# A change to a kernel

A Trainium2 kernel in raw Bass. Each change is traced through the code before it is run; then its result is given, and at the end why.

## The inputs

From the reference program:

~~~python
kernel_name = 'mk_recurrent_d1_jaxref_r8_c8ed87'
_drawn_inputs = setup_inputs
def setup_inputs(seed: int=0):
    np.random.seed(seed)
    _w = jnp.asarray
    def _L0_attn_setup():
        import jax, jax.numpy as jnp
        import numpy as np
        EMBED = 512
        H = 32
        KV = 8
        D = EMBED // H
        REP = H // KV
        def _rope(t, cos, sin):
            t = t.reshape(*t.shape[:-1], 2, D // 2)
            t1, t2 = (t[..., 0, :], t[..., 1, :])
            return jnp.concatenate([t1 * cos - t2 * sin, t1 * sin + t2 * cos], axis=-1)
        key = jax.random.key(seed)
        ks = jax.random.split(key, 7)
        B, S = (1, 256)
        x = jax.random.normal(ks[0], (B, S, EMBED), dtype=jnp.float32)
        wq = jax.random.normal(ks[1], (EMBED, EMBED), dtype=jnp.float32) * 0.02
        bq = jax.random.normal(ks[2], (EMBED,), dtype=jnp.float32) * 0.02
        wk = jax.random.normal(ks[3], (EMBED, KV * D), dtype=jnp.float32) * 0.02
        bk = jax.random.normal(ks[4], (KV * D,), dtype=jnp.float32) * 0.02
        wv = jax.random.normal(ks[5], (EMBED, KV * D), dtype=jnp.float32) * 0.02
        bv = jax.random.normal(ks[6], (KV * D,), dtype=jnp.float32) * 0.02
        return {'x': x, 'wq': wq, 'bq': bq, 'wk': wk, 'bk': bk, 'wv': wv, 'bv': bv}
    _L0_attn_in = _L0_attn_setup()
    def _L0_ffn_setup():
        import jax, jax.numpy as jnp
        import numpy as np
        C_CLAMP = 0.5
        EPS = 1e-06
        key = jax.random.key(seed)
        ks = jax.random.split(key, 6)
        B_, S, D, O, R, E = (4, 256, 512, 512, 16, 8)
        x = jax.random.normal(ks[0], (B_, S, D), dtype=jnp.float32)
        W = jax.random.normal(ks[1], (O, D), dtype=jnp.float32) * (1.0 / np.sqrt(D))
        b = jax.random.normal(ks[2], (O,), dtype=jnp.float32) * 0.01
        A = jax.random.normal(ks[3], (E, D, R), dtype=jnp.float32) * (1.0 / np.sqrt(D))
        Bm = jax.random.normal(ks[4], (E, R, O), dtype=jnp.float32) * (1.0 / np.sqrt(R))
        p_scores = jax.random.uniform(ks[5], (E,), dtype=jnp.float32)
        return {'x': x, 'W': W, 'b': b, 'A': A, 'B': Bm, 'p_scores': p_scores}
    _L0_ffn_in = _L0_ffn_setup()
    _d = {'L0_attn_x': _L0_attn_in['x'], 'L0_attn_wq': _L0_attn_in['wq'], 'L0_attn_bq': _L0_attn_in['bq'], 'L0_attn_wk': _L0_attn_in['wk'], 'L0_attn_bk': _L0_attn_in['bk'], 'L0_attn_wv': _L0_attn_in['wv'], 'L0_attn_bv': _L0_attn_in['bv'], 'L0_ffn_W': _L0_ffn_in['W'], 'L0_ffn_b': _L0_ffn_in['b'], 'L0_ffn_A': _L0_ffn_in['A'], 'L0_ffn_B': _L0_ffn_in['B'], 'L0_ffn_p_scores': _L0_ffn_in['p_scores']}
    _x0 = _d['L0_attn_x']
    _d['L0_attn_x'] = jax.random.normal(jax.random.fold_in(jax.random.key(seed), 1), (1, 1024, 512), dtype=_x0.dtype)
    del _x0
    return _d
def setup_inputs(seed=0):
    import zlib
    import numpy as np
    out = dict(_drawn_inputs(seed))
    spreads = {}
    factors = {'L0_attn_wq': 8.0,
     'L0_attn_bq': 8.0,
     'L0_attn_wk': 8.0,
     'L0_attn_bk': 8.0,
     'L0_attn_wv': 4.183,
     'L0_ffn_W': 2.852,
     'L0_ffn_b': 25.559,
     'L0_ffn_A': 5.79,
     'L0_ffn_B': 5.755,
     'L0_ffn_p_scores': 8.0,
     'L0_attn_bv': 4.493}
    for name, (base, spread) in spreads.items():
        noise = np.random.default_rng([zlib.crc32(name.encode()), seed]).standard_normal(out[name].shape)
        drawn = base * np.exp(spread * noise) if base else spread * noise
        out[name] = jnp.asarray(drawn.astype(out[name].dtype))
    for name, factor in factors.items():
        out[name] = (out[name] * factor).astype(out[name].dtype)
    return out
~~~

## The kernel

This version passes the check below. Parts that the changes do not touch are left out, as marked.

~~~python
from contextlib import ExitStack
import numpy as np
import concourse.bass as bass
from concourse import mybir
from concourse.alu_op_type import AluOpType as ALU
F32 = mybir.dt.float32
BF16 = mybir.dt.bfloat16
F32R = mybir.dt.float32r
ACT = mybir.ActivationFunctionType
AX = mybir.AxisListType
P = 128
S = 1024
E = 512
H, KV = 32, 8
D = E // H
REP = H // KV
NT = S // P
NE = E // P
HALF = S // 2
TH = NT // 2
CHUNKS = H // KV
RANK = 128
PARTS, PART_BUFS, FIRST = 2, 3, 3
Q_SLOTS = (0, 0, 1)
K_SLOTS = (0, 1, 0)
ROWS = 64
KR = D * len(Q_SLOTS)
KM = KR + 2
SLOT_DMAS = 2 * len(Q_SLOTS)
VC = 32
PB = 4
ROW_ORDER = [j // 2 + (D // 2) * (j % 2) for j in range(D)]
PARTNER = [i ^ 4 for i in range(32)]
C_CLAMP, EPS_LN, EPS_M = 0.5, 1e-5, 1e-6
PJ = ([("xT", t, "act") for t in range(4)]
      + [("k", 0, "dve"), ("xT", 4, "act"), ("xT", 5, "act"), ("q", (0, 0), "dve"), ("xT", 6, "act"), ("xT", 7, "act"),
         ("k", 1, "dve"), ("q", (0, 1), "dve")]
# ... lines 38 to 46 stand in the diff
        PJ += [("m", _i, "act")] + ([("m", _i + 1, "act")] if _i == 2 else [])
    PJ += [(_kind, _i, "act" if (_kind, _i) == ("u", 1) else "dve")]
    if (_kind, _i) == ("z", 0):
        PJ += [("max0", 0, "act")]
PJ_AT = {(kind, i): n for n, (kind, i, _) in enumerate(PJ)}
def emptied(n):
    who = PJ[n][2]
    return who, sum(w == who for _, _, w in PJ[:n + 1])
ST_PER, SM_PER = 66, 66
MAX1_AT, MAX0_AT = 9, 41
OUT1_AT, OUT0_AT = 18, 50
LOWEST = -3.0e38
BURST, LAG = 3, 2
BURSTS = -(-REP * NT // BURST)
BLOCKS = 2 + 3 * (NT - 2) // 2
CUTS = ((0, 0, 384), (0, 384, HALF), (1, 0, 256), (1, 256, HALF))
assert BLOCKS == BURSTS
def st_score(g, s, h):
    i = 4 * s + h
    return ST_PER * g + i + (i >= MAX1_AT) + (i >= MAX0_AT)
def st_max1(g):
    return ST_PER * g + MAX1_AT
def st_max0(g):
    return ST_PER * g + MAX0_AT + 1
def block_parts(b):
    if b in (0, BLOCKS - 1):
        return [(0 if b == 0 else NT - 1, 0, HALF)]
    two, third = (b - 1) // 3, (b - 1) % 3
    return [(1 + 2 * two + kt, a, z) for kt, a, z in ((CUTS[0],), CUTS[1:3], CUTS[3:])[third]]
def blocks_through(g, s):
    kt = s % NT
    return 2 * BLOCKS * g + BLOCKS * (s // NT) + (1 + (3 * kt + 1) // 2 if kt < NT - 1 else BLOCKS)
def sm_base(g):
    return 64 + SM_PER * g
def sm_score(g, j):
    return sm_base(g) + j + (1 if j >= OUT1_AT else 0) + (1 if j >= OUT0_AT else 0)
def sm_out1(g):
    return sm_base(g) + OUT1_AT
def sm_out0(g):
    return sm_base(g) + OUT0_AT + 1
LAST = KV - 1
PAIRED = (0, 2, 1, 3)
LAST_RING, LAST_MAX1 = 4, 8
BANK_C, BANK_Z, BANK_M = 2, (3, 0), 1
LAST_BANK_M = (4, "out1", 5, 6, "out0", 7, "tail")
SPLITS = {4: ((0, 1), (2,)), 5: ((3, 4), ()), 6: ((5, 6), (7, 8, 9))}
PIECE_U, PIECE_B = 2 * NE, 2 * NE + 1
PART_PAIRS = ((0, 0), (0, 1), (1, 0))
LATE_UNITS = {0: [(4, 0), (4, 1), (4, 2)], 1: [(4, 3), (4, NE), (5, 0)], 2: [(5, 1), (5, 2), (5, 3)],
              3: [(5, NE), (6, 0), (6, 1)], 4: [(6, 2), (6, 3), (6, NE)], 5: [(7, 0), (7, 1), (7, 2)],
              6: [(7, 3), (7, NE)]}
def last_score(s, k):
    i = 4 * s + k
    return i + (i >= LAST_MAX1)
def last_values(s):
    return 2 * BLOCKS * LAST + (s // 2 + 1 if s < 2 * NT - 2 else s - NT + 2)
def build(nc, x, wq, wk, wv, biases, bv, wT, b, A, B, p_sc, cosT, sinT, ident, identb, ones, out):
    ctx = ExitStack()
    with ctx:
        def sb(name, shape, dt=F32):
            return ctx.enter_context(nc.sbuf_tensor(name, shape, dt))
        def sem(name):
            return ctx.enter_context(nc.semaphore(name))
        with nc.sbuf_tensor("x_high_parts", [P, 2 * NE * HALF], F32R) as x_high_parts:
            pass
        x_sb = sb("x_sb", [P, NT, E])
        n_parts = PART_BUFS * PARTS * HALF
        wq_at = 2 * S + 4 * HALF
        with nc.sbuf_tensor("in_front_of_wq", [P, wq_at], F32):
            with nc.sbuf_tensor("wq_high", [P, NE, E], F32R) as wq_high:
                pass
        arena = sb("arena", [P, n_parts + 2 * HALF * 2 + NE * E + 2 * S])
        probs = arena[:, 0:PB * REP * HALF].rearrange("p (b h n) -> p b h n", b=PB, h=REP)
        def piece(start, *shape):
            letters = "abcd"[:len(shape)]
            return arena[:, start:start + int(np.prod(shape))].rearrange(
                f"p ({' '.join(letters)}) -> p {' '.join(letters)}", **dict(zip(letters, shape)))
# ... lines 124 to 270 left out
        halves = [(kind, i) for kind, i, _ in PJ if kind in "kq"]
# ... lines 272 to 294 left out
        def _(sp):
# ... lines 296 to 318 left out
            def low_rows():
                for n in (0, *range(2, len(halves))):
# ... lines 321 to 332 left out
            first_rows(halves.index(("q", (0, 0))), 0)
            for n, (kind, i) in enumerate(halves):
# ... lines 335 to 338 left out
                if n == len(halves) - 2:
# ... lines 340 to 400 left out
        def _(pool):
# ... lines 402 to 438 left out
                pool.wait_ge(sin_mul, n + 1)
                pool.tensor_tensor(rotated_at(n), rotated_at(n), swp[:, n % 2, :], ALU.add).then_inc(rotated, 1)
            def low_part(n):
                pool.wait_ge(part1, n + 1)
                pool.tensor_tensor(part(n, 1), rotated_at(n), part(n, 0).bitcast(F32),
                                   ALU.subtract).then_inc(part2, 1)
            def low_of_tokens(hh):
                pool.wait_ge(x_high_done, hh + 1)
                for c in range(NE):
                    pool.tensor_tensor(x_low[:, hh, c, :], xT[:, hh, c, :], x_high[:, hh, c, :].bitcast(F32),
                                       ALU.subtract).then_inc((x_low0_done, x_low1_done)[hh], 1)
            def maxima(half, count, filled, emptied_by):
                if count <= 2:
                    pool.wait_ge(sm_free, filled)
                else:
                    pool.wait_ge(max_both, filled)
                if emptied_by is not None:
                    pool.wait_ge(*emptied_by)
                pool.tensor_tensor(maxp[:, half, 0:16], row_top[:, half, :], consts[:, 3:4].broadcast_to((P, 16)),
                                   ALU.add).then_inc(max_hi, 1)
                pool.wait_ge(max_hi, count)
                pool.tensor_tensor(maxp[:, half, 16:32], row_top[:, half, :], maxp[:, half, 0:16],
                                   ALU.subtract).then_inc(max_parts, 1)
            rope_sum(0)
            for n in range(len(halves) - 2):
                low_part(n)
                if (halves[n]) == ("k", 1):
                    pool.tensor_tensor(difference, rotated_at(0), rotated_at(n), ALU.subtract).then_inc(diff_done, 1)
                if halves[n] == ("q", (0, 1)):
                    pool.wait_ge(pj_full, PJ_AT["rows of d", 0] + 1)
                    pool.wait_ge(wq_put, 2 * CHUNKS)
                    low_columns(2)
                    low_columns(3)
                    pool.wait_ge(a_high_done, 1)
                    pool.tensor_tensor(a_low[:, :, :], A_sb[:, :, :], a_high.bitcast(F32),
                                       ALU.subtract).then_inc(a_low_done, 1)
                    pool.wait_ge(pj_full, PJ_AT["q", (1, 0)] + 1)
                    low_of_tokens(0)
                if halves[n] == ("q", (1, 0)):
                    pool.wait_ge(pj_full, PJ_AT["q", (1, 1)] + 1)
                    low_of_tokens(1)
                if halves[n] == ("q", (1, 1)):
                    for k, c in enumerate((0, 1)):
                        pool.wait_ge(wT_high_done, 3 + k)
                        pool.tensor_tensor(by_columns(wT_low_parts[:, c, :]), by_columns(wT_sb[:, c, :]),
                                           wT_high(c).bitcast(F32), ALU.subtract).then_inc(wT_low_pool, 1)
                    pool.wait_ge(b_high_done, 1)
                    pool.tensor_tensor(b_low[:, :], B_sb[:, :], b_high[:, :].bitcast(F32),
                                       ALU.subtract).then_inc(b_low_done, 1)
                if halves[n] == ("q", (2, 0)):
                    maxima(0, 1, 32, None)
                if n < len(halves) - 3:
                    rope_sum(n + 1)
                if (halves[n]) == ("k", 1):
                    pool.wait_ge(diff_hi, 1)
                    pool.tensor_tensor(difference_part(1), difference, difference_part(0).bitcast(F32),
                                       ALU.subtract).then_inc(diff_lo, 1)
            def split(n):
                rope_sum(n)
                low_part(n)
            def gamma(t):
                pool.wait_ge(norm_done, 2 * t + (3 if t == 2 else 2))
                pool.tensor_tensor(gam[:, t, :], norms[:, t, :], consts[:, 1:2].broadcast_to((P, 2)),
                                   ALU.pow).then_inc(pow_step, 1)
                pool.wait_ge(pow_step, 4 * t + 1)
                pool.tensor_scalar(gam[:, t, 1:2], gam[:, t, 1:2], EPS_M, None, ALU.add).then_inc(pow_step, 1)
                pool.wait_ge(pow_step, 4 * t + 2)
                pool.tensor_tensor(gam[:, t, 1:2], gam[:, t, 1:2], consts[:, 2:3], ALU.pow).then_inc(pow_step, 1)
                pool.wait_ge(pow_step, 4 * t + 3)
                pool.tensor_tensor(gam[:, t, 0:1], gam[:, t, 0:1], gam[:, t, 1:2], ALU.mult).then_inc(pow_step, 1)
                pool.wait_ge(pow_step, 4 * t + 4)
                pool.tensor_scalar(gam[:, t, 0:1], gam[:, t, 0:1], C_CLAMP, 1.0, ALU.mult,
                                   ALU.min).then_inc(gamma_done, 1)
            def group_values(g):
                cols = slice(g * D, (g + 1) * D)
                if g >= 2:
                    pool.wait_ge(pv_done, 2 * BLOCKS * (g - 1))
                pool.tensor_tensor(vg[:, g % 2, :, 0:D], v_sb[:, :, cols],
                                   bv_sb[:, cols].unsqueeze(1).broadcast_to((P, NT, D)), ALU.add).then_inc(v_ready, 1)
            gamma(0)
            split(len(halves) - 2)
            gamma(1)
            split(len(halves) - 1)
            pool.wait_ge(pj_dve, emptied(PJ_AT["v", 1])[1])
            pool.wait_ge(bv_in, 16)
            group_values(0)
            maxima(1, 2, 64, None)
            def first_sum(t):
                pool.wait_ge(gamma_done, t + 1)
                pool.wait_ge(pj_act, emptied(PJ_AT["m", t])[1])
                pool.tensor_scalar(m_sb[:, t % 3, :], m_sb[:, t % 3, :], gam[:, t, 0:1], None,
                                   ALU.mult).then_inc(m_scaled, 1)
                pool.wait_ge(m_scaled, {2: 1, 3: 3}[t])
                pool.tensor_tensor(z_sb[:, t, :], z_sb[:, t, :], m_sb[:, t % 3, :], ALU.add).then_inc(gate_in, 1)
            def first_gate(t):
                pool.wait_ge(gate_tanh, t + 1)
                pool.tensor_scalar(m_sb[:, t % 3, :], m_sb[:, t % 3, :], 1.0, None, ALU.add).then_inc(m_scaled, 1)
                pool.wait_ge(m_scaled, {1: 2, 2: 4, 3: 5}[t])
                pool.tensor_tensor(z_sb[:, t, :], z_sb[:, t, :], m_sb[:, t % 3, :], ALU.mult).then_inc(gate_done, 1)
            gamma(2)
            first_sum(2)
            first_gate(1)
            gamma(3)
            first_sum(3)
            first_gate(2)
            def scale_turned(n, to):
                came = turned.rearrange("p (t h c) -> p t h c", t=TH, h=REP)
                sums = rsum[:, :].rearrange("p (t h) -> p t h", t=TH)
                pool.wait_ge(turned_out, n + 1)
                pool.tensor_tensor(sums, came[:, :, :, D], consts[:, 2:3].unsqueeze(2).broadcast_to((P, TH, REP)),
                                   ALU.pow).then_inc(sums_inv, 1)
                pool.wait_ge(sums_inv, n + 1)
                pool.tensor_tensor(to.rearrange("p t (h d) -> p t h d", h=REP), came[:, :, :, 0:D],
                                   sums.unsqueeze(3).broadcast_to((P, TH, REP, D)), ALU.mult).then_inc(heads_scaled, 1)
            def finish(g, half, n, gate_at):
                pool.wait_ge(heads_scaled, 2 * g + half + 1)
                cols = bass.ds(g * (REP * D), REP * D)
                ts = slice(half * TH, (half + 1) * TH)
                pool.tensor_tensor(gated[:, :, :], scaled[:, :, :], gate_at[:, :, cols],
                                   ALU.mult).then_inc(heads_gated, 1)
                pool.wait_ge(heads_gated, n + 1)
                pool.tensor_tensor(x_sb[:, ts, cols], x_sb[:, ts, cols], gated[:, :, :],
                                   ALU.add).then_inc(group_done, 1)
            def split_late(n):
                if n < NE:
                    pool.tensor_copy(late_part(n, 0), x_high[:, 1, n, :]).then_inc(late_high, 1)
                    pool.tensor_copy(late_part(n, 1), x_low[:, 1, n, :]).then_inc(late_low, 1)
                    return
                if n == NE:
                    pool.wait_ge(ffn_in, 80)
                pool.tensor_copy(late_part(n, 0), late_piece(n)).then_inc(late_high, 1)
                pool.wait_ge(late_high, n + 1)
                pool.tensor_tensor(late_part(n, 1), late_piece(n), late_part(n, 0).bitcast(F32),
                                   ALU.subtract).then_inc(late_low, 1)
            def step(g, first=False):
                early, later = SPLITS.get(g, ((), ()))
                if not first:
                    group_values(g)
                    if early:
                        pool.wait_ge(pv_done, 2 * BLOCKS * g)
                    for n in early:
                        split_late(n)
                    scale_turned(2 * g - 1, late_heads[:, :, (g - 1) * (REP * D):g * (REP * D)])
                maxima(0, 2 * g + 3, 2 * g + 1,
                       (pj_full, PJ_AT["max0", 0] + 1) if first else (st_full, st_max0(g - 1) + 1))
                if first:
                    first_gate(3)
                for n in later:
                    split_late(n)
                scale_turned(2 * g, scaled[:, :, :])
                if first:
                    pool.wait_ge(gate_done, TH)
                    for t in range(TH):
                        pool.wait_ge(x_in[t], 32)
                finish(g, 0, g, z_sb)
                maxima(1, 2 * g + 4, 2 * g + 2, (st_full, st_max1(g) + 1))
            step(0, first=True)
            for g in range(1, LAST):
                step(g)
            def add_late(t):
                pool.wait_ge(gate_done, t + 1)
                pool.wait_ge(x_in[t], 32)
                held = late_heads[:, t - TH, 0:LATE]
                pool.tensor_tensor(held, held, late_gate[:, t - TH, 0:LATE], ALU.mult).then_inc(late_scaled, 1)
# ... lines 603 to 615 left out
        def _(act):
# ... lines 617 to 625 left out
                    hh = t // (NT - 1)
                    act.wait_ge(pj_act, (hh + 1) * TH)
                    act.wait_ge(xn_done, (hh + 1) * TH)
                    act.activation(x_high[:, hh], xT[:, hh], ACT.Copy).then_inc(x_high_done, 1)
            def cast(n):
                act.wait_ge(rotated, n + 1)
                if n == FIRST + PART_BUFS:
                    act.wait_ge(first_put[1], 48)
                if n >= FIRST + PART_BUFS:
                    act.wait_ge(stacked[n - PART_BUFS], 16 * SLOT_DMAS)
                act.activation(part(n, 0), rotated_at(n), ACT.Copy).then_inc(part1, 1)
            def put_k(what, i):
                e = PJ_AT[what, i]
                act.wait_ge(pj_full, e + 1)
                rows = slice(i * ROWS, i * ROWS + KR)
                act.activation(k_first[rows, :], pj(e)[rows, :], ACT.Copy).then_inc(pj_act, 1)
            def put_q():
                for h in range(REP):
                    e = PJ_AT["rows of q", h]
                    act.wait_ge(pj_full, e + 1)
                    act.activation(qA[0:ROWS + KR, 0, 0, h, :], pj(e)[0:ROWS + KR, :], ACT.Copy).then_inc(pj_act, 1)
            def keep_u(hh):
                e = PJ_AT["u", hh]
                act.wait_ge(a_in, 32)
                act.wait_ge(pj_full, e + 1)
                act.activation(u_high_part[:, :] if hh == 0 else uT[:, HALF:S], pj(e), ACT.Copy,
                               scale=p_sb[:, 0:1]).then_inc(u_high_done if hh == 0 else pj_act, 1)
            def first_relu(e):
                act.wait_ge(sm_full, 2 * e + 1)
                if e >= 2:
                    act.wait_ge(sm_free, 2 * (e - 1))
                act.activation(relus[:, e % 2, :], sm[:, 2 * e % 4, :], ACT.Relu).then_inc(relu_done, 1)
            def gate_tanh_of(t):
                act.wait_ge(gate_in, t + 1)
                act.activation(m_sb[:, t % 3, :], dense(t), ACT.Tanh, scale=0.5).then_inc(gate_tanh, 1)
            def square_of_m(t, norms_in):
                n = PJ_AT["m", t]
                act.wait_ge(pj_full, n + 1)
                if t == 2:
                    act.wait_ge(pj_full, PJ_AT["m", TH - 1] + 1)
                if t >= 3:
                    act.wait_ge(gate_done, t - 2)
                if t >= 1:
                    act.wait_ge(norm_done, norms_in)
                act.activation(junk[:, 1, :], pj(n), ACT.Square,
                               accum_out=norms[:, t, 1:2]).then_inc(norm_done, 1)
                act.activation(m_sb[:, t % 3, :], pj(n), ACT.Copy).then_inc(pj_act, 1)
            def square_of_z(t):
                if t == TH - 1:
                    act.wait_ge(dense3_free, 1)
                    act.wait_ge(norm_done, 2 * t + 1)
                else:
                    act.wait_ge(pj_dve, emptied(PJ_AT["z", t])[1])
                act.activation(junk[:, 0, :], z_sb[:, t, :], ACT.Square,
                               accum_out=norms[:, t, 0:1]).then_inc(norm_done, 1)
            def squares(t):
                square_of_m(t, 2 * t)
                square_of_z(t)
            for n in range(3):
                cast(n)
            put_q()
            act.wait_ge(diff_done, 1)
            act.activation(difference_part(0), difference, ACT.Copy).then_inc(diff_hi, 1)
            cast(3)
            put_k("rows of k", 1)
            put_k("rows of d", 0)
            def high_of_wT(c):
                act.wait_ge(ffn_in, 48)
                act.wait_ge(wq_low_done, 4)
                act.wait_ge(pj_full, PJ_AT["q", (1, 1)] + 1)
                act.activation(wT_high(c), by_columns(wT_sb[:, c, :]), ACT.Copy).then_inc(wT_high_done, 1)
            entry, waiting = 0, None
            for kind, i, rows in MIXED:
                if kind == "v":
                    cast(waiting)
                    waiting = None
                if (kind, i) == ("z", 2):
# ... lines 703 to 709 stand in the diff
                        high_of_wT(WT_HIGH[kind, i, r])
                    if (kind, i, r) == B_HIGH:
                        act.activation(b_high[:, :], B_sb[:, :], ACT.Copy).then_inc(b_high_done, 1)
                    first_relu(entry)
                    entry += 1
                    if (kind, i, r) == ("q", (1, 0), 1):
# ... lines 716 to 726 stand in the diff
                    keep_u(i)
                if kind == "z" and i != 2:
                    squares(i)
                if (kind, i) == ("z", 0):
                    act.wait_ge(pj_full, PJ_AT["max0", 0] + 1)
                    act.activation(maxT[:, 0, :], pj(PJ_AT["max0", 0]).bitcast(BF16)[0:32, 0:P],
                                   ACT.Copy).then_inc(pj_act, 1)
            def evacuate(blocks, half, free):
                act.wait_ge(pv_done, blocks)
                if free is not None:
                    act.wait_ge(*free)
                act.activation(heads[half], oT[:, :], ACT.Copy).then_inc(heads_out, 1)
            def copy_turned(n, at):
                act.wait_ge(sm_full, at + 1)
                act.wait_ge(heads_scaled, n)
                act.activation(turned, sm[:, at % 4, :], ACT.Copy).then_inc(turned_out, 1)
            def step(g, first=False):
                for s in range(16):
                    for h in range(REP):
                        if 4 * s + h == OUT1_AT and not first:
                            copy_turned(2 * g - 1, sm_out1(g))
                        if 4 * s + h == OUT0_AT:
                            copy_turned(2 * g, sm_out0(g))
                        if 4 * s + h == MAX1_AT:
                            act.wait_ge(st_full, st_max1(g) + 1)
                            if not first:
                                act.wait_ge(max_in, 16 * 2 * g)
                            act.activation(maxT[:, 1, :], st[:, st_max1(0) % 3, :].bitcast(BF16)[0:32, 0:P],
                                           ACT.Copy).then_inc(st_free, 1)
                        if 4 * s + h == MAX0_AT:
                            act.wait_ge(st_full, st_max0(g) + 1)
                            act.wait_ge(max_in, 16 * (2 * g + 1))
                            act.activation(maxT[:, 0, :], st[:, st_max0(0) % 3, :].bitcast(BF16)[0:32, 0:P],
                                           ACT.Copy).then_inc(st_free, 1)
                        act.wait_ge(st_full, st_score(g, s, h) + 1)
                        if h == 0 and not (first and s < PB):
                            act.wait_ge(pv_done, blocks_through(g, s - PB) if s >= PB
                                        else blocks_through(g - 1, s - PB + 16))
                        if first and h == 0 and s == 0:
                            act.wait_ge(sin_mul, len(halves))
                        if first and h == 0 and s == 1:
                            act.wait_ge(part2, len(halves))
                        if first and h == 0 and s == 2:
                            act.wait_ge(dense3_full, 1)
                        if first and h == 0 and s == 3:
                            act.wait_ge(stacked[len(halves) - 1], 16 * SLOT_DMAS)
                        act.activation(probs[:, s % PB, h, :], st[:, st_score(0, s, h) % 3, :], ACT.Exp,
                                       scale=float(D) ** -0.5).then_inc(st_free, 1)
                        if first and (s, h) == (0, 2):
                            square_of_z(2)
                        if first and (s, h) == (2, 1):
                            square_of_z(3)
                        if first and (s, h) in ((1, 1), (5, 3), (8, 3)):
                            gate_tanh_of({1: 1, 5: 2, 8: 3}[s])
                        if (s, h) == (1, 1) and not first:
                            evacuate(blocks_through(g - 1, 2 * NT - 1), 1, (sm_full, sm_out1(g - 1) + 1))
                        if (s, h) == (9, 1):
                            evacuate(blocks_through(g, NT - 1), 0, None if first else (sm_full, sm_out0(g - 1) + 1))
            step(0, first=True)
            for g in range(1, LAST):
                step(g)
            for s in range(2 * NT):
                if 4 * s == LAST_MAX1:
                    act.wait_ge(last_full, LAST_MAX1 + 1)
                    act.wait_ge(max_in, 16 * 2 * LAST)
                    act.activation(maxT[:, 1, :], last_bank(LAST_MAX1).bitcast(BF16)[0:32, 0:P],
                                   ACT.Copy).then_inc(last_free, 1)
                act.wait_ge(pv_done, last_values(s - PB) if s >= PB else blocks_through(LAST - 1, s - PB + 2 * NT))
                for k, h in enumerate(PAIRED):
                    act.wait_ge(last_full, last_score(s, k) + 1)
                    act.activation(probs[:, s % PB, h, :], last_bank(last_score(s, k)), ACT.Exp,
                                   scale=float(D) ** -0.5).then_inc(last_free, 1)
                if s == 1:
                    evacuate(2 * BLOCKS * LAST, 1, (sm_full, sm_out1(LAST - 1) + 1))
                if s == NT + 1:
                    evacuate(last_values(NT - 1), 0, (sm_full, sm_out0(LAST - 1) + 1))
                if s in (7, 10, 13):
                    gate_tanh_of({7: 4, 10: 5, 13: 6}[s])
            gate_tanh_of(7)
            evacuate(last_values(2 * NT - 1), 1, (m_full, LAST_BANK_M.index("out1") + 1))
        @block.vector
        def _(dve):
            def normalise(t):
                dve.wait_ge(rstd_done, t + 1)
                if t >= 2:
                    dve.wait_ge(pj_full, PJ_AT["xT", t - 2] + 1)
                dve.tensor_scalar(xn[:, t % 2, :], x_sb[:, t, :], mv[:, t, 0:1], rstd[:, t:t + 1],
                                  ALU.subtract, ALU.mult).then_inc(xn_done, 1)
            dve.memset(zeros, 0.0).then_inc(zeros_set, 1)
            for t in range(NT):
                dve.wait_ge(x_in[t], 16)
                dve.bn_stats(stats[:, t, :], x_sb[:, t, :]).then_inc(stats_done, 1)
                dve.wait_ge(stats_done, t + 1)
                dve.bn_aggr(mv[:, t, :], stats[:, t, :]).then_inc(mean_var, 1)
                if t >= 1:
                    normalise(t - 1)
            normalise(NT - 1)
            def rope(kind, i):
                n = halves.index((kind, i))
                col = CHUNKS if kind == "k" else i[0]
                hh = i if kind == "k" else i[1]
                e = PJ_AT[kind, i]
                tok = slice(hh * HALF, (hh + 1) * HALF)
                dve.wait_ge(pj_full, e + 1)
                if n >= 2:
                    dve.wait_ge(part2, n - 1)
                if n == 4:
                    dve.wait_ge(diff_done, 1)
                dve.scalar_tensor_tensor(rotated_at(n), pj(e), bias[:, col, 0:1], cos_sb[:, tok],
                                         ALU.add, ALU.mult).then_inc(cos_mul, 1)
                dve.stream_shuffle(swp[:, n % 2, :], pj(e), PARTNER).then_inc(pj_dve, 1)
                dve.wait_ge(pj_dve, emptied(e)[1])
                dve.scalar_tensor_tensor(swp[:, n % 2, :], swp[:, n % 2, :], bias[:, col, 1:2], sin_sb[:, tok],
                                         ALU.add, ALU.mult).then_inc(sin_mul, 1)
            dve.wait_ge(small_in, 64)
            dve.wait_ge(tab_in, 64)
            for kind, i in halves[:4]:
                rope(kind, i)
            def keep_values(hh):
                e = PJ_AT["v", hh]
                dve.wait_ge(pj_full, e + 1)
                dve.tensor_copy(v_sb[:, hh * TH:(hh + 1) * TH, :],
                                pj(e).rearrange("p (t n) -> p t n", t=TH)).then_inc(pj_dve, 1)
            keep_values(0)
            def top_of_sum(to, bank, n):
                dve.wait_ge(relu_done, n + 1)
                return dve.tensor_tensor_reduce(relus[:, n % 2, :], bank, relus[:, n % 2, :], 1.0, LOWEST,
                                                ALU.add, ALU.max, to)
            def first_row_max(e):
                dve.wait_ge(sm_full, 2 * e + 2)
                top_of_sum(row_top[:, e // 16, e % 16:e % 16 + 1], sm[:, (2 * e + 1) % 4, :], e).then_inc(sm_free, 2)
            def row_max(g, j, count):
                n, e = sm_score(g, j), j // 2
                dve.wait_ge(sm_full, n + 1)
                dve.tensor_reduce(half_top[:, e // 16, e % 16, j % 2:j % 2 + 1], sm[:, n % 4, :], AX.X,
                                  ALU.max).then_inc(sm_free, count)
            def both_halves(g, half):
                dve.wait_ge(sm_free, sm_score(g, 32 * half + 31) + 1)
                dve.wait_ge(max_parts, 2 * g + half + 1)
                dve.tensor_tensor(row_top[:, half, :], half_top[:, half, :, 0], half_top[:, half, :, 1],
                                  ALU.max).then_inc(max_both, 1)
            def gate_sum(t):
                dve.wait_ge(gamma_done, t + 1)
                if t < TH:
                    dve.wait_ge(pj_act, emptied(PJ_AT["m", t])[1])
                dve.scalar_tensor_tensor(dense(t), m_sb[:, t % 3, :], gam[:, t, 0:1], dense(t),
                                         ALU.mult, ALU.add).then_inc(gate_in, 1)
            def gate(t):
# ... lines 875 to 881 stand in the diff
                                  wT_high(c).bitcast(F32), ALU.subtract).then_inc(wT_low_dve, 1)
            def low_of_u():
                dve.wait_ge(u_high_done, 1)
                dve.scalar_tensor_tensor(u_low, pj(PJ_AT["u", 0]), p_sb[:, 0:1], u_high_part[:, :].bitcast(F32),
                                         ALU.mult, ALU.subtract).then_inc(pj_dve, 1)
            def add_b(t):
                e = PJ_AT["z", t]
                dve.wait_ge(pj_full, e + 1)
                dve.tensor_tensor(z_sb[:, t, :], pj(e), b_sb[:, :], ALU.add).then_inc(pj_dve, 1)
            n = 0
            for kind, i, rows in MIXED:
# ... lines 893 to 900 stand in the diff
                        low_of_wT(WT_LOW[kind, i, r] - 2, WT_LOW[kind, i, r])
                    if (kind, i, r) in gate_work:
                        stage, t = gate_work[kind, i, r]
                        stage(t)
                if kind == "q":
                    rope("q", i)
                if (kind, i) == ("u", 0):
# ... lines 908 to 915 stand in the diff
                dve.wait_ge(m_full, use + 1)
                dve.wait_ge(heads_scaled, n)
                if done is not None:
                    dve.wait_ge(group_done, done)
                dve.reciprocal(rsum[:, :].rearrange("p (t h) -> p t h", t=TH), bank[:, :, :, D]).then_inc(sums_inv, 1)
                dve.wait_ge(sums_inv, n + 1)
                dve.tensor_tensor(to.rearrange("p t (h d) -> p t h d", h=REP), bank[:, :, :, 0:D],
                                  rsum[:, :].rearrange("p (t h) -> p t h", t=TH).unsqueeze(3)
                                  .broadcast_to((P, TH, REP, D)), ALU.mult).then_inc(heads_scaled, 1)
                dve.wait_ge(heads_scaled, n + 1)
                dve.sem_inc(m_free, 1)
            def group(g, first=False):
                for j in range(64):
                    if j == 1 and not first:
                        both_halves(g - 1, 1)
                    if j == 33:
                        both_halves(g, 0)
                    row_max(g, j, 2 if j in (OUT1_AT - 1, OUT0_AT - 1) else 1)
                    if first and j == 5:
                        dve.wait_ge(dense3_full, 1)
                        dve.tensor_tensor(z_sb[:, TH - 1, :], oT[:, :], b_sb[:, :], ALU.add).then_inc(dense3_free, 1)
            group(0, first=True)
            for g in range(1, LAST):
                group(g)
            both_halves(LAST - 1, 1)
            def late_dense(t):
                unread = uT[:, 0:HALF]
                use = LAST_BANK_M.index(t)
                dve.wait_ge(z_full, t - TH + 1)
                dve.tensor_tensor(dense(t), sm[:, BANK_Z[t % 2], :], b_sb[:, :], ALU.add).then_inc(z_free, 1)
                dve.wait_ge(gate_done, t - 2)
                dve.wait_ge(m_full, use + 1)
                dve.tensor_copy(m_sb[:, t % 3, :], sm[:, BANK_M, :]).then_inc(m_free, 1)
                dve.wait_ge(z_free, t - TH + 1)
                dve.wait_ge(m_free, use + 1)
                for k, values in ((1, m_sb[:, t % 3, :]), (0, dense(t))):
                    dve.wait_ge(norm_done, 2 * t + 1 - k)
                    dve.scalar_tensor_tensor(unread, values, 1.0, values, ALU.mult, ALU.mult,
                                             accum_out=norms[:, t, k:k + 1]).then_inc(norm_done, 1)
            late_dense(4)
            scale_heads("out1", 2 * LAST - 1, late_heads[:, :, LATE - REP * D:LATE], None)
            gate_sum(4)
            late_dense(5)
            gate(4)
            gate_sum(5)
            late_dense(6)
            gate(5)
            gate_sum(6)
            scale_heads("out0", 2 * LAST, scaled[:, :, :], LAST)
            late_dense(7)
            gate(6)
            gate_sum(7)
            gate(7)
            scale_heads("tail", 2 * LAST + 1, scaled[:, :, :], LAST + 1)
            dve.tensor_tensor(scaled[:, :, :], scaled[:, :, :], late_gate[:, :, LATE:E], ALU.mult).then_inc(last_gated, 1)
            dve.wait_ge(last_gated, 1)
            for t in range(TH, NT):
                dve.wait_ge(x_in[t], 32)
            dve.tensor_tensor(x_sb[:, TH:NT, LATE:E], x_sb[:, TH:NT, LATE:E], scaled[:, :, :],
                              ALU.add).then_inc(group_done, 1)
        @block.tensor
        def _(pe):
            def claim(n):
                if n >= 4:
                    who, count = emptied(n - 4)
                    pe.wait_ge(pj_act if who == "act" else pj_dve, count)
            def project(kind, i, weight, columns, moving, rows=0):
                n = PJ_AT[kind, i]
                claim(n)
                for c in range(NE):
                    mm = pe.matmul(pj(n), weight[:, c, columns], moving[:, c, :], start=(c == 0), stop=(c == NE - 1))
                    if c == NE - 1:
                        mm.then_inc(pj_full, 1)
                    if c % 2 == 1:
                        for _ in range(max(0, min(2, rows - (c - 1)))):
                            next_maximum()
            def project_parts(kind, i, stationary, moving, rows):
                n = PJ_AT[kind, i]
# ... lines 994 to 1042 left out
            def put_rows(kind, i):
# ... lines 1044 to 1047 left out
                for which in range(PARTS):
# ... lines 1049 to 1051 left out
                    else:
                        of = halves.index(("k", i) if kind == "rows of k" else ("q", (0, 0)))
# ... lines 1054 to 1069 left out
            for kind, i, _ in PJ[:PJ_AT["q", (1, 0)]]:
# ... lines 1071 to 1077 left out
                elif kind == "k":
# ... lines 1079 to 1081 left out
                elif kind == "q":
                    pe.wait_ge(wq_put, 2)
                    project("q", i, wq_sb, slice(0, P), xT[:, i[1]])
                elif kind == "v":
# ... lines 1086 to 1099 left out
            def next_maximum():
# ... lines 1101 to 1107 left out
                elif e == 16:
# ... lines 1109 to 1169 left out
            for n in (0, *range(2, len(halves) - 2)):
# ... lines 1171 to 1193 left out
            def group(g, first=False):
                rows = slice(ROWS * (g % 2), ROWS * (g % 2) + KM)
                for i in range(64):
# ... lines 1197 to 1224 left out
                    elif half == 1:
                        values(g, 0, burst - LAG + BLOCKS)
                    elif first:
# ... lines 1228 to 1247 left out
            def claim_last(n):
                if n >= LAST_RING:
                    pe.wait_ge(last_free, n - LAST_RING + 1)
                elif n == 3:
# ... lines 1252 to 1274 left out
            def late_unit(t, c):
                if c < NE:
                    if c == 0 and t < TH + 2:
                        pe.wait_ge(sm_free, sm_score(LAST - 1, 62) + 1)
                    elif c == 0:
# ... lines 1280 to 1293 left out
            def last_group():
                pe.wait_ge(low_in, 48)
                pe.wait_ge(late_low, 2 * NE + 2)
                for u in range(NT):
# ... lines 1298 to 1313 left out
                    elif u < NT - 1:
# ... lines 1315 to 1321 left out
            for n in range(len(halves) - 2, len(halves)):
# ... lines 1323 to 1370 left out
~~~

## The check

Each version is built for the chip and then run in the instruction-level simulator with its race detector on. The run must end, and the outputs must be finite and agree with the reference within bounds. A version can fail by a data race, a semaphore race, a deadlock, NaN or inf, wrong values, a read of memory that it has not written, or a refusal by the build. The simulator fills memory that was never written with NaN and refuses most reads of bytes that still belong to an earlier tile.

## Change 1, to the kernel above

~~~diff
--- before.py
+++ after.py
@@ -38,9 +38,10 @@
       + [("rows of q", h, "act") for h in range(REP)]
       + [("v", 0, "dve"), ("rows of k", 1, "act"), ("rows of d", 0, "act")])
 MIXED = [("q", (1, 0), 4), ("v", 1, 0), ("q", (1, 1), 4), ("u", 0, 3), ("q", (2, 0), 3), ("u", 1, 3), ("q", (2, 1), 3),
-         ("z", 0, 3), ("q", (3, 0), 2), ("z", 1, 2), ("q", (3, 1), 2), ("z", 2, 3)]
+         ("z", 0, 3), ("q", (3, 0), 2), ("q", (3, 1), 2), ("z", 1, 2), ("z", 2, 3)]
 WT_HIGH = {("u", 0, 0): 2, ("u", 0, 1): 3, ("q", (2, 0), 0): 0, ("q", (2, 0), 1): 1}
 B_HIGH = ("u", 0, 2)
+CAST_LATER = (("u", 0), ("z", 2))
 WT_LOW = {("u", 0, 2): 2, ("u", 1, 1): 3}
 for _kind, _i, _rows in MIXED:
     if _kind == "z":
@@ -703,7 +704,7 @@
                     square_of_m(2, 4)
                     square_of_m(3, 5)
                 for r in range(rows):
-                    if r == 2 and waiting is not None:
+                    if r == 2 and waiting is not None and (kind, i) not in CAST_LATER:
                         cast(waiting)
                         waiting = None
                     if (kind, i, r) in WT_HIGH:
@@ -716,11 +717,13 @@
                         act.wait_ge(a_in, 32)
                         act.wait_ge(pj_full, PJ_AT["xT", NT - 1] + 1)
                         act.activation(a_high, A_sb[:, :, :], ACT.Copy).then_inc(a_high_done, 1)
-                    if (kind, i, r) == ("z", 1, 1):
+                    if (kind, i, r) == ("q", (3, 1), 1):
                         gate_tanh_of(0)
                 if kind == "q":
+                    if waiting is not None:
+                        cast(waiting)
                     waiting = halves.index((kind, i))
-                elif waiting is not None:
+                elif waiting is not None and (kind, i) != CAST_LATER[0]:
                     cast(waiting)
                     waiting = None
                 if kind == "u":
@@ -875,7 +878,7 @@
                 dve.wait_ge(gate_tanh, t + 1)
                 dve.scalar_tensor_tensor(dense(t), m_sb[:, t % 3, :], 1.0, dense(t),
                                          ALU.add, ALU.mult).then_inc(gate_done, 1)
-            gate_work = {("z", 1, 0): (gate_sum, 0), ("q", (3, 1), 0): (gate, 0), ("z", 2, 0): (gate_sum, 1)}
+            gate_work = {("q", (3, 1), 0): (gate_sum, 0), ("z", 1, 0): (gate, 0)}
             def low_of_wT(k, c):
                 dve.wait_ge(wT_high_done, k + 1)
                 dve.tensor_tensor(by_columns(wT_low_parts[:, c, :]), by_columns(wT_sb[:, c, :]),
@@ -893,8 +896,6 @@
                 if (kind, i) == ("z", 0):
                     dve.wait_ge(ffn_in, 48)
                 for r in range(rows):
-                    if (kind, i, r) == ("z", 2, 2):
-                        add_b(2)
                     first_row_max(n)
                     n += 1
                     if (kind, i, r) in WT_LOW:
@@ -908,8 +909,9 @@
                     low_of_u()
                 if kind == "v":
                     keep_values(i)
-                if kind == "z" and i != 2:
+                if kind == "z":
                     add_b(i)
+            gate_sum(1)
             def scale_heads(what, n, to, done):
                 use = LAST_BANK_M.index(what)
                 bank = sm[:, BANK_M, :].rearrange("p (t h c) -> p t h c", t=TH, h=REP)
~~~

### Trace

1. The diff, hunk by hunk.
 - MIXED: `("q", (3, 1), 2)` moves in front of `("z", 1, 2)`, so PJ, PJ_AT and the `pj` ring order change.
 - `CAST_LATER = (("u", 0), ("z", 2))` is a new Python name.
 - ACT: the `r == 2` cast is skipped for those two entries.
 - ACT: `gate_tanh_of(0)` moves to `("q", (3, 1), 1)`; a "q" entry first casts whatever waits; the `elif` cast is skipped for ("u", 0). Semaphores: part1, rotated, stacked, gate_in, gate_tanh.
 - DVE: `gate_work` loses `(gate_sum, 1)`; gate_sum(0) goes to q(3,1) row 0 and gate(0) to z1 row 0.
 - DVE: `add_b(2)` moves from inside the z2 rows to after them; gate_sum(1) follows the loop. Semaphores: pj_full, pj_act, pj_dve, gate_in, gamma_done.

2. New PJ by hand. xT, k and q entries fill 0 to 11, rows of q 12 to 15, v0 16, rows of k 17, rows of d 18, q10 19, v1 20, q11 21, u0 22, q20 23, u1 24, q21 25, m0 26, z0 27, max0 28, q30 29, q31 30, m1 31, z1 32, m2 33, m3 34, z2 35. Before the change, 30 to 32 were m1, z1, q31.
 `halves` keeps kinds "k" and "q" only: k0, q00, k1, q01, q10, q11, q20, q21, q30, q31, numbered 0 to 9. That order is unchanged, and len(halves) is 10.

3. Does each engine still empty its entries in PJ order, as `emptied(n)` counts them? ACT: u1, m0, max0, m1, m2, m3, by keep_u(1), squares(0), the max0 copy, squares(1), then the two square_of_m calls at z2. DVE: q30, q31 by rope, then z1 and z2 by add_b. Both agree with the list. `claim(32)` asks for entry 28, max0, which ACT copies in the z0 trip. The count closes.

4. Which trip does each cast land in now? The ACT loop is run by hand.
 - q10: waiting = 4. v1: cast(4), waiting None.
 - q11: waiting = 5. u0: the r == 2 cast is skipped, and the `elif` is skipped because (kind, i) equals CAST_LATER[0]; keep_u(0) runs.
 - q20: at r == 2 waiting is 5 and the entry is not in CAST_LATER, so cast(5) runs there; then waiting = 6.
 - u1: at r == 2 cast(6). q21: waiting = 7. z0: at r == 2 cast(7), then squares(0) and the max0 copy.
 - q30 (2 rows): waiting = 8.
 - q31 (2 rows, no r == 2): the new `if waiting is not None: cast(waiting)` runs cast(8); waiting = 9.
 - z1 (2 rows, no r == 2): `elif waiting is not None and (kind, i) != CAST_LATER[0]` is true, so cast(9) runs; then `squares(1)`.
 - z2: waiting is None, so the ("z", 2) exemption does nothing.
 No cast is lost and none runs twice. Cast 9 used to run at z2, after squares(1); it now runs in the z1 trip, in front of squares(1).

5. Does the delay of cast(5) stall anything? Pool's low_part(5) waits `part1` at 6, and rope_sum(6) comes after it. ACT needs rotated 7 only for cast(6), at u1. DVE's rope for q20 is n = 6 and waits `part2` at 5, from low_part(4), whose cast(4) ran at v1. In the u0 trip ACT waits only wT loads, relu inputs, b and u, none printed as resting on cast(5). The left-out PE and sync lines that use these parts cannot be checked here; nothing printed objects.

6. Moved gate work: gate_sum(0) on DVE at q31 row 0 waits gamma_done 1 and pj_act through m0. Pool's gamma(0) follows the loop to n = 7, which ends at low_part(7) behind cast(7) in the z0 trip, and it waits norm_done 2, from squares(0). ACT reaches all of that before q31. gate_tanh_of(0) at q31 row 1 then waits gate_in 1, which this gate_sum gives. gate(0) at z1 row 0 waits gate_tanh 1. These links run forward.

7. Can cast(8) at the end of q31 go ahead? It waits rotated 9. Pool does `gamma(0)` and then `split(len(halves) - 2)`, which is rope_sum(8) and low_part(8). rope_sum(8) waits sin_mul 9, from DVE's rope of q30, a trip earlier. Yes.

8. Can cast(9) go ahead where it now stands? `act.wait_ge(rotated, n + 1)` asks for rotated >= 10. The tenth increment is rope_sum(9), called only from `split(len(halves) - 1)`: the Pool loop over range(8) calls rope_sum up to 7, and split(8) gives the ninth.
 Pool's program order is `gamma(0)`, `split(len(halves) - 2)`, `gamma(1)`, `split(len(halves) - 1)`. So gamma(1) stands in front of rope_sum(9), and its first line is `pool.wait_ge(norm_done, 2 * t + (3 if t == 2 else 2))`, which for t = 1 is norm_done >= 4.
 Who raises norm_done? square_of_m and square_of_z on ACT, one each, and late_dense on DVE. squares(0) gives 1 and 2. squares(1) gives 3 and 4. late_dense is in the last group, after every MIXED row.
 At cast(9), ACT has done only squares(0), so norm_done stands at 2. squares(1) is the later statement of the same trip: the `elif` cast precedes `if kind == "z" and i != 2: squares(i)`.
 The cycle is: ACT cast(9) waits rotated 10; Pool reaches rope_sum(9) only past gamma(1); gamma(1) waits norm_done 4; ACT raises it only past cast(9). A wait blocks the instructions behind it in its own stream, and the Trainium skill's architecture overview gives each engine one instruction stream of its own, synchronised through semaphores. Nothing else can break the ring.

9. Would the old order have escaped? There z1's `elif` ran cast(8), needing rotated 9, which stands before gamma(1); cast(9) came at z2 after squares(1). The swap of z1 and q31 is what put 9 in that place.

10. Remaining places: gate_sum(1) after the DVE loop waits gamma_done 2, which also rests on gamma(1), so DVE would stall there too at the latest. add_b(2) after the rows still writes z_sb[2], which ACT reads in step(0) at (0, 2) behind its pj_dve wait. Neither gives an earlier failure, and the operands there are the old ones.

11. Weighing: one fault was found, and it holds on every schedule, since it follows from program order and semaphore counts alone (2 against 4, 9 against 10). No race is seen in the lines run before it. The forecast is that ACT and Pool stop on each other in the z1 trip and the run does not end.

Verdict before the run: it deadlocks (chance of passing: 3 in 100).

### Result

The version deadlocked.

~~~text
DeadlockException: Deadlock detected!
simulate(): machine quiescent with 47 timeline(s) still parked — deadlock:
  core 0 I-167: parked on SemWait { wait: SyncWait { sync_type: semaphore, id: 173, ant_name: Some("sm_full"), wait_mode: sem_ge_imm, wait_value: Some(64), wait_reg: None }, receive_overhead_ns: 0 }
  core 0 I-2474: parked on SemWait { wait: SyncWait { sync_type: semaphore, id: 173, ant_name: Some("sm_full"), wait_mode: sem_ge_imm, wait_value: Some(60), wait_reg: None }, receive_overhead_ns: 11 }
  core 0 I-3977: parked on SemWait { wait: SyncWait { sync_type: semaphore, id: 126, ant_name: Some("pj_act"), wait_mode: sem_ge_imm, wait_value: Some(18), wait_reg: None }, receive_overhead_ns: 29 }
~~~

## Trying a fix

Step 8 found it. The printed `pj_act` 18 is `claim(35)` wanting m1, which `squares(1)` copies behind `cast(9)`; `sm_full` 60 is `first_row_max(29)`, starved at z2. `sm_full` 64 likely follows. The list is cut: three of 47. Repair: leave `cast(9)` until z2.

~~~diff
--- before.py
+++ after.py
@@ -724,5 +724,5 @@
                         cast(waiting)
                     waiting = halves.index((kind, i))
-                elif waiting is not None and (kind, i) != CAST_LATER[0]:
+                elif waiting is not None and (kind, i) not in (CAST_LATER[0], ("z", 1)):
                     cast(waiting)
                     waiting = None
@@ -910,7 +910,8 @@
                 if kind == "v":
                     keep_values(i)
+                if (kind, i) == ("z", 2):
+                    gate_sum(1)
                 if kind == "z":
                     add_b(i)
-            gate_sum(1)
             def scale_heads(what, n, to, done):
                 use = LAST_BANK_M.index(what)
~~~

`squares(1)` now precedes `cast(9)`, so `gamma(1)` gets norm_done 4 and `rope_sum(9)` follows. Pool's `first_sum(2)` could raise gate_in beside DVE's late `gate_sum(1)`. Putting `gate_sum(1)` before `add_b(2)` orders it through pj_dve and norm_done. Its own waits need only `squares(1)` and `gamma(1)`, so no ring forms. Left-out PE and sync waits remain the risk. Chance of passing: 82 in 100.

The patched version passed the check.

The run confirms that `squares(1)` ahead of `cast(9)` breaks the ring; the patched version was not run on a chip. It cures the fault and keeps the new order, giving up the early `cast(9)`. "could raise gate_in beside" guesses at left-out PE lines, which may already order `gate_sum(1)` before `first_sum(2)`. No run tested that hunk alone, so it is unproven, and it makes `add_b(2)` wait for `gamma(1)`.

## Why change 1 failed

A wait may rest only on increments that its own stream does not hold back, directly or through another engine. The first kernel kept this: z1's `elif` cast 8, and cast 9 came at z2, after `squares(1)`. The rule follows from the code's semaphore counts; the Trainium skill's architecture overview gives each engine its own stream, synchronised by semaphores, so a chip would hang too (not run).

The trace in hindsight. The forecast was right, by the real cause, and step 8 decided it. Recounted, steps 2, 4 and 8 hold, including ten halves, z2 at entry 35, and m1 as the eighteenth `pj_act`.

Step 5 is false in "waits only wT loads, relu inputs, b and u": `high_of_wT` also has `act.wait_ge(wq_low_done, 4)` and a `pj_full` wait for q(1,1), `first_relu` also waits `sm_free`, and the b copy has no wait of its own. The outcome does not depend on it.

If the waiter at `sm_full` 60 is DVE, as is likely, DVE had passed `gate(0)`, as step 6 argued, and stopped before the `gate_sum(1)` of step 10. Step 10 did not ask whether `first_sum(2)` on Pool could raise `gate_in` before that late `gate_sum(1)`. The printed lines alone show no order between the two in the failing version; the patched version supplies one.

To carry over. When a reorder of a schedule list shifts which deferred call lands in which trip, recompute each landing and compare the wait it makes with the producer engine's program order, including unrelated waits that stand in front of the producing call.
